# A change to a kernel

A Trainium2 kernel in raw Bass. Each change is traced through the code before it is run; then its result is given, and at the end why.

## The inputs

The reference program's inputs, by name, type and shape:

~~~text
x: float32 [32, 64, 512]
ctx_4096: float32 [32, 64, 512]
g_xattn: float32 [1]
g_ffn: float32 [1]
L0_xattn_Wq: float32 [4096, 512]
L0_xattn_Wk: float32 [1024, 512]
L0_xattn_Wv: float32 [1024, 512]
L0_xattn_Wd: float32 [512, 4096]
L0_ffn_qweight: int32 [512, 384]
L0_ffn_weight_scale: float32 [512, 1]
L0_ffn_weight_zero_point: float32 [512, 1]
L0_ffn_bias: float32 [512]
~~~

## The kernel

This version passes the check below. Parts that the changes do not touch are left out, as marked.

~~~python
from contextlib import ExitStack
import concourse.bass as bass
from concourse import mybir
F32 = mybir.dt.float32
F16 = mybir.dt.float16
I32 = mybir.dt.int32
ALU = mybir.AluOpType
ACT = mybir.ActivationFunctionType
AX = mybir.AxisListType
P = 128
B, S, D = 32, 64, 512
HEADS, GROUPS, DK = 32, 8, 128
HPG = HEADS // GROUPS
KC = D // P
TOKENS = B * S
BT = 512
BLOCKS = TOKENS // BT
TILES = BT // P
BPB = BT // S
# ... lines 20 to 26 stand in the diff
Q_SCALE = 2.0 ** -15
K_SCALE = 2.0 ** -20
P_SCALE = 2.0 ** 10
# ... lines 30 to 35 left out
def build(nc, x, ctxT, wqT, wkT, wvT, wdT, g_x, g_f, qw, w_scale, w_zero, bias, out):
    with ExitStack() as stack:
        def sb(name, shape, dt=F32):
            return stack.enter_context(nc.sbuf_tensor(name, shape, dt))
        def bank(name):
            return stack.enter_context(nc.psum_tensor(name, [P, BT], F32))
        def sem(name):
            return stack.enter_context(nc.semaphore(name))
        xacc = sb("xacc", [P, BLOCKS * TILES, D])
        xT = sb("xT", [P, 2, KC, TOKENS], F16)
        cT = sb("cT", [P, 2, KC, TOKENS], F16)
        raw_q = sb("raw_q", [P, HPG, KC, DK])
        raw_k = sb("raw_k", [P, KC, DK])
        raw_v = sb("raw_v", [P, KC, DK])
        raw_d = sb("raw_d", [P, HPG, D])
        wq = sb("wq", [P, 2, HPG, KC, DK], F16)
        wk = sb("wk", [P, 2, KC, DK], F16)
        wv = sb("wv", [P, 2, KC, DK], F16)
        wd = sb("wd", [P, 2, HPG, D], F16)
        q = sb("q", [P, 2, BPB, HPG, S], F16)
        k = sb("k", [P, 2, BT], F16)
        v_nat = sb("v_nat", [P, TILES, 2, DK], F16)
        v_dup = sb("v_dup", [P, 2, BPB, 2, DK], F16)
        sc = sb("sc", [P, PAIRS, BPB, S])
        pr = sb("pr", [P, PAIRS, BPB, 2, S], F16)
        pT = sb("pT", [P, BPB, HPG, S], F16)
        att = sb("att", [P, 2, HPG, BT], F16)
        shared = sb("shared", [P, 4096])
        c_raw = shared[:, :].rearrange("p (s n) -> p s n", s=2)
        ff_raw = shared[:, 0:1536].bitcast(I32).rearrange("p (c n) -> p c n", c=3)
# ... lines 66 to 74 stand in the diff
        row_sum = sb("row_sum", [P, PAIRS, BPB])
        row_inv = sb("row_inv", [P, PAIRS, BPB])
        gates = sb("gates", [P, 2])
        tg = sb("tg", [P, 2])
        tgy = sb("tgy", [P, 1])
        w_max = sb("w_max", [P, 4])
        w_all = sb("w_all", [P, 4])
        w_grd = sb("w_grd", [P, 4])
        w_pow = sb("w_pow", [P, 4])
        w_inv = sb("w_inv", [P, 4])
        w_mul = sb("w_mul", [P, 4])
# ... lines 86 to 94 left out
        c_mul = sb("c_mul", [P, BLOCKS])
        bn = sb("bn", [P, TILES, 6])
        mv = sb("mv", [P, TILES, 2])
# ... lines 98 to 100 left out
        rstd = sb("rstd", [P, TILES])
        x_sum = sb("x_sum", [P, BLOCKS * TILES])
        pa = [bank("pa0"), bank("pa1")]
        py = [bank("py0"), bank("py1")]
# ... lines 105 to 114 stand in the diff
        stored = sem("stored")
        const_0 = sem("const_0")
        const_ok = sem("const_ok")
        tanh_ok = sem("tanh_ok")
        tgy_ok = sem("tgy_ok")
        w_max_ok = sem("w_max_ok")
        w_max_seen = sem("w_max_seen")
        w_red_ok = sem("w_red_ok")
        w_grd_ok = sem("w_grd_ok")
        w_pow_ok = sem("w_pow_ok")
        w_inv_ok = sem("w_inv_ok")
        w_mul_ok = sem("w_mul_ok")
# ... lines 127 to 130 left out
        wk_hi, wk_lo = sem("wk_hi"), sem("wk_lo")
        wv_hi, wv_lo = sem("wv_hi"), sem("wv_lo")
        wd_hi, wd_lo = sem("wd_hi"), sem("wd_lo")
# ... lines 134 to 139 stand in the diff
        xn_ok = sem("xn_ok")
        x_hi, x_lo = sem("x_hi"), sem("x_lo")
        xT_mm = sem("xT_mm")
# ... lines 143 to 155 left out
        pT_mm, pT_ok = sem("pT_mm"), sem("pT_ok")
        av_mm, av_hi, av_lo = sem("av_mm"), sem("av_hi"), sem("av_lo")
        y_mm, y_ok = sem("y_mm"), sem("y_ok")
# ... lines 159 to 165 stand in the diff
        def groups(eng, step):
            for tb in range(BLOCKS):
                step(0, tb, True, False)
            with eng.Fori(1, GROUPS - 1) as g:
                for tb in range(BLOCKS):
                    step(g, tb, False, False)
            for tb in range(BLOCKS):
# ... lines 173 to 178 stand in the diff
        @block.sync
        def _(sp):
            def load_x(tb):
# ... lines 182 to 194 stand in the diff
                sp.wait_ge(v_hi, m + 1)
                sp.wait_ge(v_lo, m + 1)
                for half in range(2):
# ... lines 198 to 205 stand in the diff
            load_ctx(0)
            load_x(1)
            load_ctx(1)
            load_x(2)
            load_x(3)
            duplicate_v(0, 0)
            load_ctx(2)
            def step(g, tb, first, last):
                _, tbm, m = following(g, tb)
                if first and tb == 1:
                    load_ctx(3)
                if not last and tb == 0:
                    sp.wait_ge(wq_hi, 4 * (g + 1))
                    sp.wait_ge(wq_lo, 4 * (g + 1))
                    sp.wait_ge(wk_hi, g + 1)
# ... lines 221 to 233 stand in the diff
                    sp.dma_start(ff_rows[:, BIAS_ROW, :], bias.partition_broadcast(P)).then_inc(ff_ld, 16)
                if last and tb > 1:
                    store(tb - 2)
                if not (last and tb == BLOCKS - 1):
# ... lines 238 to 244 stand in the diff
            store(BLOCKS - 1)
            sp.wait_ge(stored, 16 * BLOCKS * TILES)
        @block.gpsimd
        def _(pool):
# ... lines 249 to 251 left out
            pool.affine_select(out=ident[:, :], in_=ident[:, :], compare_op=ALU.not_equal, fill=1.0, base=0,
                               pattern=[[-1, P]], channel_multiplier=1).then_inc(const_ok, 1)
            for half in range(2):
                pool.wait_ge(const_ok, half + 1)
                rows = mask[half * S:(half + 1) * S, 0, :]
                pool.affine_select(out=rows, in_=rows, compare_op=ALU.is_ge, fill=MASKED, base=0,
                                   pattern=[[-1, S]], channel_multiplier=1).then_inc(const_ok, 1)
            def reduce_ctx(tb):
# ... lines 260 to 281 stand in the diff
                for t in range(tb * TILES, (tb + 1) * TILES):
                    if t == 0:
                        pool.wait_ge(row_ok, 3)
                    pool.wait_ge(xn_ok, BLOCKS * TILES + t + 1)
                    pool.tensor_tensor(xacc[:, t, :], xacc[:, t, :], ff_rows[:, BIAS_ROW, :],
                                       ALU.add).then_inc(xb_ok, 1)
# ... lines 288 to 290 left out
        def _(act):
            def split_ctx(tb):
                act.wait_ge(c_ld[tb], 16)
# ... lines 294 to 306 stand in the diff
            def split_wd(g):
                wait(act, y_mm, 16 * g)
                for h in range(HPG):
                    act.activation(wd[:, HI, h, :], raw_d[:, h, :], ACT.Copy, scale=w_mul[:, 3:4]).then_inc(wd_hi, 1)
            def q_part(m, h):
                act.wait_ge(q_mm, 4 * m + h + 1)
                act.activation(q[:, HI, :, h, :], pa[h % 2][:, :].rearrange("p (b s) -> p b s", b=BPB), ACT.Copy,
                               scale=Q_SCALE).then_inc(q_hi, 1)
            def k_part(m):
                act.wait_ge(k_mm, m + 1)
                act.activation(k[:, HI, :], pa[0][:, :], ACT.Copy, scale=K_SCALE).then_inc(k_hi, 1)
            def v_part(m, par):
                act.wait_ge(v_mm, m + 1)
                wait(act, v_dup_ld[1 - par], 32 * (m + par))
                act.activation(v_nat[:, :, HI, :], pa[1][:, :].rearrange("p (t n) -> p t n", t=TILES), ACT.Copy,
# ... lines 322 to 329 stand in the diff
                at = t % (BLOCKS * TILES) * P
                act.copy(xT[:, :, :, at:at + P],
                         av[t % 2][:, :].bitcast(F16).rearrange("p (c k n) -> p c k n", c=2, k=KC)).then_inc(xT_ok, 1)
# ... lines 333 to 335 left out
            def p_part(n, p):
                act.wait_ge(norm_ok, 2 * n + p + 1)
                act.copy(pr[:, p, :, HI, :], sc[:, p, :, :]).then_inc(p_hi, 1)
            def p_transposed(n, p):
                act.wait_ge(pT_mm, 2 * n + p + 1)
                act.copy(pT[:, :, 2 * p:2 * p + 2, :],
                         pp[:, :].bitcast(F16).rearrange("p (b e s) -> p b e s", b=BPB, e=2)).then_inc(pT_ok, 1)
            def av_part(n, j):
                act.wait_ge(av_mm, 4 * n + j + 1)
                for bb in range(2):
                    at = (2 * j + bb) * S
                    last = act.activation(att[:, HI, :, at:at + S],
# ... lines 348 to 360 stand in the diff
                        split_wq(g, h)
# ... lines 362 to 387 stand in the diff
                ahead = not (last and tb == BLOCKS - 1)
                reweigh = tb == 2 and not last
                ln = (tb + 2) * TILES if first and tb < 2 else (BLOCKS + tb - 1) * TILES if last and tb > 0 else None
                if ahead:
                    q_part(m, 0)
                exp(n, 0)
                if tb == 0:
                    if not first:
                        act.wait_ge(wd_ld, 16 * (g + 1))
                    split_wd(g)
                if ahead:
# ... lines 399 to 409 stand in the diff
                if ahead:
# ... lines 411 to 434 stand in the diff
                dve.wait_ge(red_ok, count)
                dve.tensor_scalar(guarded[:, cols], raw[:, cols], 1e-30, None, ALU.max).then_inc(grd_ok, 1)
                dve.wait_ge(grd_ok, count)
                dve.tensor_scalar(pow2[:, cols].bitcast(I32), guarded[:, cols].bitcast(I32), EXPONENT, None,
                                  ALU.bitwise_and).then_inc(pow_ok, 1)
                dve.wait_ge(pow_ok, count)
                dve.reciprocal(inverse[:, cols], pow2[:, cols]).then_inc(inv_ok_, 1)
                dve.wait_ge(inv_ok_, count)
                dve.tensor_scalar(factor[:, cols], inverse[:, cols], W_SCALE, None, ALU.mult).then_inc(mul_ok, 1)
            def ctx_max(tb):
# ... lines 445 to 464 stand in the diff
                                         raw_d[:, :, :].rearrange("p h n -> p (h n)"))):
                    if i not in which:
                        continue
                    if i == 3:
# ... lines 469 to 481 stand in the diff
                    dve.tensor_copy(w_now[:, :], w_prod[:, :]).then_inc(w_now_ok, 1)
                    dve.wait_ge(w_now_ok, g + 1)
                dve.tensor_scalar(f_score[:, cols], c_pow[:, cols], w_now[:, 0:1], SCORE_UNSCALE,
                                  ALU.mult, ALU.mult).then_inc(f_ok, 1)
                wait(dve, y_ok, 16 * g)
                dve.tensor_scalar(f_y[:, cols], c_pow[:, cols], w_now[:, 1:2], tgy[:, 0:1],
                                  ALU.mult, ALU.mult).then_inc(f_ok, 1)
                dve.wait_ge(f_ok, count)
            def lo_part(out, in0, scale, hi, done):
                dve.scalar_tensor_tensor(out=out, in0=in0, scalar=scale, in1=hi,
                                         op0=ALU.mult, op1=ALU.subtract).then_inc(done, 1)
            def split_wq(g, h):
                dve.wait_ge(wq_hi, 4 * g + h + 1)
                lo_part(wq[:, LO, h, :, :], raw_q[:, h, :, :], w_mul[:, 0:1], wq[:, HI, h, :, :], wq_lo)
# ... lines 496 to 505 left out
            def q_part(m, h):
                dve.wait_ge(q_hi, 4 * m + h + 1)
                lo_part(q[:, LO, :, h, :], pa[h % 2][:, :].rearrange("p (b s) -> p b s", b=BPB), Q_SCALE,
                        q[:, HI, :, h, :], q_lo)
# ... lines 510 to 516 left out
            def scores(n, tb, p):
                dve.wait_ge(s_mm, 2 * n + p + 1)
                dve.scalar_tensor_tensor(out=sc[:, p, :, :], in0=ps[:, :].rearrange("p (b s) -> p b s", b=BPB),
                                         scalar=f_score[:, tb:tb + 1], in1=mask[:, :, :].to_broadcast([P, BPB, S]),
                                         op0=ALU.mult, op1=ALU.add).then_inc(s_masked, 1)
# ... lines 522 to 524 left out
                dve.tensor_tensor(sc[:, p, :, :], sc[:, p, :, :],
                                  row_max[:, p, :].unsqueeze(2).to_broadcast([P, BPB, S]),
                                  ALU.subtract).then_inc(shifted, 1)
            def normalise(n, p):
                dve.wait_ge(exp_ok, 2 * n + p + 1)
                dve.tensor_reduce(row_sum[:, p, :], sc[:, p, :, :], AX.X, ALU.add).then_inc(sum_ok, 1)
# ... lines 531 to 533 left out
                dve.scalar_tensor_tensor(out=sc[:, p, :, :], in0=sc[:, p, :, :], scalar=P_SCALE,
                                         in1=row_inv[:, p, :].unsqueeze(2).to_broadcast([P, BPB, S]),
                                         op0=ALU.mult, op1=ALU.mult).then_inc(norm_ok, 1)
            def p_part(n, p):
                dve.wait_ge(p_hi, 2 * n + p + 1)
                dve.tensor_tensor(pr[:, p, :, LO, :], sc[:, p, :, :], pr[:, p, :, HI, :],
                                  ALU.subtract).then_inc(p_lo, 1)
            def av_part(n, j):
                dve.wait_ge(av_hi, 4 * n + j + 1)
                for bb in range(2):
                    at = (2 * j + bb) * S
                    last = dve.scalar_tensor_tensor(
                        out=att[:, LO, :, at:at + S],
                        in0=av[j % 2][:, bb * 256:(bb + 1) * 256].rearrange("p (h s) -> p h s", h=HPG),
                        scalar=AV_SCALE, in1=att[:, HI, :, at:at + S], op0=ALU.mult, op1=ALU.subtract)
                last.then_inc(av_lo, 1)
            def y_part(n, tb, j):
                dve.wait_ge(y_mm, 4 * n + j + 1)
# ... lines 552 to 565 stand in the diff
                dve.wait_ge(mv_ok, TILES * (call + 1))
                count = 13 * call
                def chained(ins):
                    nonlocal count
                    count += 1
                    ins.then_inc(rs_ok, 1)
                    dve.wait_ge(rs_ok, count)
                chained(dve.tensor_scalar(var_e[:, :], mv[:, :, 1], LN_EPS, None, ALU.add))
                chained(dve.tensor_scalar(rs[:, 4, :].bitcast(I32), var_e[:, :].bitcast(I32), 1, None,
                                          ALU.logical_shift_right))
                chained(dve.tensor_scalar(rs[:, 0, :].bitcast(I32), rs[:, 4, :].bitcast(I32), -1.0, float(RSQRT_MAGIC),
                                          ALU.mult, ALU.add))
                for i in range(3):
                    y = rs[:, i, :]
                    chained(dve.tensor_tensor(rs_t[:, 0, :], y, y, ALU.mult))
                    chained(dve.scalar_tensor_tensor(out=rs_t[:, 1, :], in0=rs_t[:, 0, :], scalar=-0.5, in1=var_e[:, :],
                                                     op0=ALU.mult, op1=ALU.mult))
# ... lines 583 to 596 stand in the diff
                for j, (word, shift) in enumerate(((0, 0), (0, 6), (1, 0), (2, 0))):
                    dve.tensor_scalar(xn[:, j % 2, :].bitcast(I32), ff_raw[:, word, :], shift, 63,
                                      ALU.logical_shift_right, ALU.bitwise_and).then_inc(ffw_int, 1)
                    dve.wait_ge(ffw_int, j + 1)
                    dve.tensor_copy(ff_w[:, j, :], xn[:, j % 2, :].bitcast(I32)).then_inc(ffw_ok, 1)
                dve.tensor_scalar(ff_rows[:, ZERO_ROW, :], ff_rows[:, ZERO_ROW, :], -1.0, None,
                                  ALU.mult).then_inc(row_ok, 1)
                dve.tensor_scalar(ff_rows[:, SCALE_ROW, :], ff_rows[:, SCALE_ROW, :], tg[:, 1:2], 1.0 / XN_SCALE,
# ... lines 605 to 644 stand in the diff
                ahead = not (last and tb == BLOCKS - 1)
                reweigh = tb == 2 and not last
                ln = (tb + 2) * TILES if first and tb < 2 else (BLOCKS + tb - 1) * TILES if last and tb > 0 else None
                if first:
                    if tb == 0:
                        dve.wait_ge(const_ok, 3)
                    unscale(g, slice(tb, tb + 1), 2 * (tb + 1))
                elif tb == 0:
                    unscale(g, slice(0, BLOCKS), 2 * BLOCKS + 2 * g)
                scores(n, tb, 0)
                if ahead:
                    q_part(m, 0)
                scores(n, tb, 1)
# ... lines 658 to 700 stand in the diff
                            split_wq(g + 1, 2 * j)
                            split_wq(g + 1, 2 * j + 1)
# ... lines 703 to 716 stand in the diff
            def product(out, stationary, moving, count):
                for i in range(count):
                    for a, b in PASSES:
                        last = pe.matmul(out, stationary(a, i), moving(b, i),
                                         start=(i == 0 and (a, b) == PASSES[0]),
                                         stop=(i == count - 1 and (a, b) == PASSES[-1]))
                return last
            def q_unit(gm, tbm, m, h, in_first):
                pe.wait_ge(wq_hi, 4 * gm + h + 1)
                pe.wait_ge(wq_lo, 4 * gm + h + 1)
                if h == 0:
                    if in_first:
                        pe.wait_ge(xT_ok, TILES * (tbm + 1))
                    wait(pe, k_hi, m)
                    wait(pe, k_lo, m)
                elif h == 1:
                    wait(pe, v_hi, m)
                    wait(pe, v_lo, m)
# ... lines 735 to 737 left out
                product(pa[h % 2][:, :], lambda a, i: wq[:, a, h, i, :], lambda b, i: xT[:, b, i, toks(tbm)],
                        KC).then_inc(q_mm, 1)
            def k_unit(gm, tbm, m, in_first):
                pe.wait_ge(wk_hi, gm + 1)
# ... lines 742 to 748 stand in the diff
                        KC).then_inc(k_mm, 1)
            def v_unit(gm, tbm, m, tiles):
# ... lines 751 to 755 left out
                for t in tiles:
                    at = tbm * BT + t * P
                    last = product(pa[1][:, t * P:(t + 1) * P], lambda a, i: cT[:, a, i, at:at + P],
                                   lambda b, i: wv[:, b, i, :], KC)
                if TILES - 1 in tiles:
                    last.then_inc(v_mm, 1)
            def score_unit(n, p):
# ... lines 763 to 767 left out
                wait(pe, s_masked, 2 * n + p)
# ... lines 769 to 775 left out
            def p_transpose(n, p):
                pe.wait_ge(p_hi, 2 * n + p + 1)
                pe.wait_ge(p_lo, 2 * n + p + 1)
                wait(pe, pT_ok, 2 * n + p)
# ... lines 780 to 784 left out
            def av_unit(n, par, j):
# ... lines 786 to 788 left out
                wait(pe, av_hi, 4 * n + j - 1)
                wait(pe, av_lo, 4 * n + j - 1)
# ... lines 791 to 797 left out
            def y_unit(g, n, j):
# ... lines 799 to 803 left out
                wait(pe, y_ok, 4 * n + j - 1)
                product(py[j % 2][:, :], lambda a, h: att[:, a, h, j * P:(j + 1) * P],
                        lambda b, h: wd[:, b, h, :], HPG).then_inc(y_mm, 1)
            def ln_transpose(t, av_before):
                pe.wait_ge(x_hi, t + 1)
                pe.wait_ge(x_lo, t + 1)
                wait(pe, xT_ok, t - 1)
                wait(pe, av_hi, av_before)
                wait(pe, av_lo, av_before)
                bank16 = av[t % 2][:, :].bitcast(F16)
# ... lines 814 to 822 stand in the diff
            def ffn_unit(t, y_before):
                if t == 0:
                    pe.wait_ge(ffw_ok, 4)
                pe.wait_ge(xT_ok, BLOCKS * TILES + t + 1)
                if t % TILES < 2:
                    pe.wait_ge(y_ok, y_before)
                wait(pe, f_zero, t - 1)
                for i in range(KC):
                    for a in (HI, LO):
                        last = pe.matmul(py[t % 2][:, :], xT[:, a, i, t * P:(t + 1) * P], ff_w[:, i, :],
                                         start=(i == 0 and a == HI), stop=(i == KC - 1 and a == LO))
# ... lines 834 to 845 left out
            def step(g, tb, first, last):
                n = 4 * g + tb
                gm, tbm, m = following(g, tb)
                ahead = not (last and tb == BLOCKS - 1)
                in_first = first and tbm > 0
                ln = (tb + 2) * TILES if first and tb < 2 else (BLOCKS + tb - 1) * TILES if last and tb > 0 else None
# ... lines 852 to 878 left out
                if ffn:
                    pe.wait_ge(f_zero, (tb - 1) * TILES)
# ... lines 881 to 927 left out
~~~

## The check

Each version is built for the chip and then run in the instruction-level simulator with its race detector on. The run must end, and the outputs must be finite and agree with the reference within bounds. A version can fail by a data race, a semaphore race, a deadlock, NaN or inf, wrong values, a read of memory that it has not written, or a refusal by the build. The simulator fills memory that was never written with NaN and refuses most reads of bytes that still belong to an earlier tile. The race detector takes semaphore waits and drains, with what follows from them, as order. Queue order serves between TensorE's matmuls and transposes, except in the row-tile case below; on another engine it does not order a compute instruction's write after an earlier compute instruction's read, whatever the distance. It also counts as data races, when nothing orders them, two engines on one PSUM bank and 32-partition quadrant, reads included; two matmuls from different row tiles of one tiling mode into one bank and quadrant; and two Pool instructions in which different Q7 cores both read or both write the same 16 partitions, the cores being counted from each operand's start partition. A wait on an engine's compute instruction covers its earlier compute instructions. Most reads of SBUF or PSUM bytes last written under another tensor's name are refused, padding included.

## Change 1, to the kernel above

~~~diff
--- before.py
+++ after.py
@@ -20,7 +20,8 @@
 PAIRS = HPG // 2
 HI, LO = 0, 1
 PASSES = ((HI, HI), (HI, LO), (LO, HI))
-UNITS = 10
+SLOTS = 3
+FFN_POOL_TILES = 2 * TILES
 LN_EPS = 1e-5
 XN_SCALE = 2.0 ** 8
 W_SCALE = 2.0 ** 12
@@ -66,9 +67,9 @@
         ff_w = shared[:, 1536:2560].bitcast(F16).rearrange("p (j n) -> p j n", j=4)
         ff_rows = shared[:, 2560:4096].rearrange("p (r n) -> p r n", r=3)
         ZERO_ROW, SCALE_ROW, BIAS_ROW = range(3)
-        xn = sb("xn", [P, 2, D])
-        xs = sb("xs", [P, 2, D])
-        xh = sb("xh", [P, 2, 2, D], F16)
+        xn = sb("xn", [P, SLOTS, D])
+        xh = sb("xh", [P, SLOTS, 2, D], F16)
+        xs = [raw_k[:, :, :].rearrange("p k n -> p (k n)"), raw_v[:, :, :].rearrange("p k n -> p (k n)")]
         ident = sb("ident", [P, P], F16)
         mask = sb("mask", [P, 1, S])
         row_max = sb("row_max", [P, PAIRS, BPB])
@@ -105,10 +106,12 @@
         av = [bank("av0"), bank("av1")]
         ps = bank("ps")
         pp = bank("pp")
+        x0_ld = [sem(f"x0_ld{i}") for i in range(TILES)]
         x_ld = [sem(f"x_ld{i}") for i in range(BLOCKS)]
         c_ld = [sem(f"c_ld{i}") for i in range(BLOCKS)]
         g_ld = sem("g_ld")
-        wqkv_ld = sem("wqkv_ld")
+        wq_ld = sem("wq_ld")
+        wkv_ld = sem("wkv_ld")
         wd_ld = sem("wd_ld")
         ff_ld = sem("ff_ld")
         v_dup_ld = [sem("v_dup_ld0"), sem("v_dup_ld1")]
@@ -134,6 +137,7 @@
         c_max_ok, c_red_ok, c_grd_ok, c_pow_ok, c_inv_ok, c_mul_ok = [
             sem(s) for s in ("c_max_ok", "c_red_ok", "c_grd_ok", "c_pow_ok", "c_inv_ok", "c_mul_ok")]
         c_hi, c_lo = sem("c_hi"), sem("c_lo")
+        c_scaled = sem("c_scaled")
         bn_ok = sem("bn_ok")
         mv_ok = sem("mv_ok")
         rs_ok = sem("rs_ok")
@@ -159,7 +163,8 @@
         ffw_int, ffw_ok = sem("ffw_int"), sem("ffw_ok")
         row_ok = sem("row_ok")
         f_mm = sem("f_mm")
-        f_zero, f_scaled, xb_ok, f_out = sem("f_zero"), sem("f_scaled"), sem("xb_ok"), sem("f_out")
+        f_zero, f_scaled, xb_ok = sem("f_zero"), sem("f_scaled"), sem("xb_ok")
+        out_pool, out_dve = sem("out_pool"), sem("out_dve")
         def wait(eng, s, count):
             if not isinstance(count, int) or count > 0:
                 eng.wait_ge(s, count)
@@ -173,6 +178,8 @@
                 step(GROUPS - 1, tb, False, True)
         def following(g, tb):
             return (g, tb + 1, 4 * g + tb + 1) if tb + 1 < BLOCKS else (g + 1, 0, 4 * g + BLOCKS)
+        def scales(g):
+            return g + 2
         def toks(tb):
             return slice(tb * BT, (tb + 1) * BT)
         block = stack.enter_context(nc.Block())
@@ -182,13 +189,14 @@
                 sp.dma_start(xacc[:, tb * TILES:(tb + 1) * TILES, :],
                              x[tb * TILES:(tb + 1) * TILES].rearrange("t p d -> p t d")).then_inc(x_ld[tb], 16)
             def load_ctx(tb):
-                wait(sp, c_hi, tb - 1)
-                wait(sp, c_lo, tb - 1)
+                wait(sp, c_scaled, tb - 1)
+                wait(sp, c_lo, 4 * (tb - 1))
                 sp.dma_start(c_raw[:, tb % 2, :], ctxT[tb]).then_inc(c_ld[tb], 16)
-            def load_qkv(g):
-                sp.dma_start(raw_k[:, :, :], wkT[g].rearrange("p (k n) -> p k n", k=KC)).then_inc(wqkv_ld, 16)
-                sp.dma_start(raw_q[:, :, :, :], wqT[g].rearrange("p (h k n) -> p h k n", h=HPG, k=KC)).then_inc(wqkv_ld, 16)
-                sp.dma_start(raw_v[:, :, :], wvT[g].rearrange("p (k n) -> p k n", k=KC)).then_inc(wqkv_ld, 16)
+            def load_q(g):
+                sp.dma_start(raw_q[:, :, :, :], wqT[g].rearrange("p (h k n) -> p h k n", h=HPG, k=KC)).then_inc(wq_ld, 16)
+            def load_kv(g):
+                sp.dma_start(raw_k[:, :, :], wkT[g].rearrange("p (k n) -> p k n", k=KC)).then_inc(wkv_ld, 16)
+                sp.dma_start(raw_v[:, :, :], wvT[g].rearrange("p (k n) -> p k n", k=KC)).then_inc(wkv_ld, 16)
             def load_d(g):
                 sp.dma_start(raw_d[:, :, :], wdT[g].rearrange("p (h n) -> p h n", h=HPG)).then_inc(wd_ld, 16)
             def duplicate_v(m, par):
@@ -198,8 +206,10 @@
                     for src in range(2):
                         sp.dma_start(v_dup[half * S:(half + 1) * S, par, src::2, :, :],
                                      v_nat[src * S:(src + 1) * S, :, :, :]).then_inc(v_dup_ld[par], 16)
-            load_x(0)
-            load_qkv(0)
+            load_q(0)
+            for t in range(TILES):
+                sp.dma_start(xacc[:, t, :], x[t]).then_inc(x0_ld[t], 16)
+            load_kv(0)
             load_d(0)
             sp.dma_start(gates[:, 0:1], g_x.partition_broadcast(P)).then_inc(g_ld, 16)
             sp.dma_start(gates[:, 1:2], g_f.partition_broadcast(P)).then_inc(g_ld, 16)
@@ -221,13 +231,14 @@
                     sp.wait_ge(wk_lo, g + 1)
                     sp.wait_ge(wv_hi, g + 1)
                     sp.wait_ge(wv_lo, g + 1)
-                    load_qkv(g + 1)
+                    load_q(g + 1)
+                    load_kv(g + 1)
                     sp.wait_ge(wd_hi, 4 * (g + 1))
                     sp.wait_ge(wd_lo, 4 * (g + 1))
                     load_d(g + 1)
                 if last and tb == 0:
-                    sp.wait_ge(c_hi, BLOCKS)
-                    sp.wait_ge(c_lo, BLOCKS)
+                    sp.wait_ge(c_scaled, BLOCKS)
+                    sp.wait_ge(c_lo, 4 * BLOCKS)
                     sp.dma_start(ff_raw, qw.rearrange("c p n -> p c n")).then_inc(ff_ld, 16)
                     sp.dma_start(ff_rows[:, ZERO_ROW, :], w_zero.partition_broadcast(P)).then_inc(ff_ld, 16)
                     sp.dma_start(ff_rows[:, SCALE_ROW, :], w_scale.partition_broadcast(P)).then_inc(ff_ld, 16)
@@ -238,7 +249,10 @@
                     duplicate_v(m, tbm % 2)
             def store(tb):
                 for t in range(tb * TILES, (tb + 1) * TILES):
-                    sp.wait_ge(f_out, t + 1)
+                    if t < FFN_POOL_TILES:
+                        sp.wait_ge(out_pool, t + 1)
+                    else:
+                        sp.wait_ge(out_dve, t - FFN_POOL_TILES + 1)
                     sp.dma_start(out[t], xacc[:, t, :]).then_inc(stored, 16)
             groups(sp, step)
             store(BLOCKS - 2)
@@ -260,22 +274,57 @@
                 pool.wait_ge(c_max_ok, tb + 1)
                 pool.partition_all_reduce(c_all[:, tb:tb + 1], c_max[:, tb:tb + 1], P,
                                           bass.bass_isa.ReduceOp.max).then_inc(c_red_ok, 1)
-            def reduce_w(g):
-                pool.wait_ge(w_max_ok, 4 * (g + 1))
+            def reduce_w(maxima, cols):
+                pool.wait_ge(w_max_ok, maxima)
                 pool.sem_inc(w_max_seen, 1)
-                pool.partition_all_reduce(w_all[:, :], w_max[:, :], P,
+                pool.partition_all_reduce(w_all[:, cols], w_max[:, cols], P,
                                           bass.bass_isa.ReduceOp.max).then_inc(w_red_ok, 1)
+            def ctx_lo(tb):
+                pool.wait_ge(c_hi, tb + 1)
+                pool.wait_ge(c_scaled, tb + 1)
+                for kc in range(KC):
+                    pool.tensor_tensor(cT[:, LO, kc, toks(tb)], c_raw[:, tb % 2, kc * BT:(kc + 1) * BT],
+                                       cT[:, HI, kc, toks(tb)], ALU.subtract).then_inc(c_lo, 1)
+            def ln_lo(t):
+                pool.wait_ge(x_hi, t + 1)
+                pool.tensor_tensor(xh[:, t % SLOTS, LO, :], xn[:, t % SLOTS, :], xh[:, t % SLOTS, HI, :],
+                                   ALU.subtract).then_inc(x_lo, 1)
             pool.wait_ge(const_ok, 3)
-            reduce_w(0)
+            reduce_w(1, slice(0, 1))
             pool.wait_ge(w_red_ok, 1)
+            for t in range(3):
+                ln_lo(t)
+            pool.wait_ge(x_lo, 3)
+            reduce_w(4, slice(1, 4))
+            pool.wait_ge(w_red_ok, 2)
+            ln_lo(3)
+            pool.wait_ge(x_lo, 4)
             reduce_ctx(0)
             pool.wait_ge(c_red_ok, 1)
+            ctx_lo(0)
+            for t in range(TILES, 2 * TILES):
+                ln_lo(t)
+            pool.wait_ge(x_lo, 2 * TILES)
             reduce_ctx(1)
             def step(g, tb, first, last):
-                if first and tb in (1, 2):
-                    reduce_ctx(tb + 1)
-                if not last and tb == (2 if first else 1):
-                    reduce_w(g + 1)
+                if first and tb < 3:
+                    if tb > 0:
+                        pool.wait_ge(x_lo, (tb + 1) * TILES)
+                        reduce_ctx(tb + 1)
+                    pool.wait_ge(c_red_ok, tb + 2)
+                    ctx_lo(tb + 1)
+                if first and tb < 2:
+                    for t in range(TILES):
+                        ln_lo((tb + 2) * TILES + t)
+                if not last and tb == 1:
+                    if first:
+                        pool.wait_ge(x_lo, BLOCKS * TILES)
+                    reduce_w(4 * (g + 2), slice(0, 4))
+                if last and tb > 1:
+                    for t in range((tb - 2) * TILES, (tb - 1) * TILES):
+                        pool.wait_ge(xb_ok, t + 1)
+                        pool.wait_ge(f_scaled, t + 1)
+                        pool.tensor_tensor(xacc[:, t, :], xacc[:, t, :], xs[t % 2], ALU.add).then_inc(out_pool, 1)
                 if last and tb > 0:
                     residual(tb - 1)
             def residual(tb):
@@ -294,13 +343,15 @@
                 act.wait_ge(c_mul_ok, tb + 1)
                 act.activation(cT[:, HI, :, toks(tb)], c_raw[:, tb % 2, :].rearrange("p (k n) -> p k n", k=KC),
                                ACT.Copy, scale=c_mul[:, tb:tb + 1]).then_inc(c_hi, 1)
+                act.activation(c_raw[:, tb % 2, :], c_raw[:, tb % 2, :], ACT.Copy,
+                               scale=c_mul[:, tb:tb + 1]).then_inc(c_scaled, 1)
             def split_wq(g, h):
                 if h == 0:
-                    act.wait_ge(w_mul_ok, g + 1)
+                    act.wait_ge(w_mul_ok, scales(g) if not isinstance(g, int) or g > 0 else 1)
                 act.activation(wq[:, HI, h, :, :], raw_q[:, h, :, :], ACT.Copy,
                                scale=w_mul[:, 0:1]).then_inc(wq_hi, 1)
             def split_wk(g):
-                act.wait_ge(w_mul_ok, g + 1)
+                act.wait_ge(w_mul_ok, scales(g))
                 act.activation(wk[:, HI, :, :], raw_k[:, :, :], ACT.Copy, scale=w_mul[:, 1:2]).then_inc(wk_hi, 1)
             def split_wv(g):
                 act.activation(wv[:, HI, :, :], raw_v[:, :, :], ACT.Copy, scale=w_mul[:, 2:3]).then_inc(wv_hi, 1)
@@ -322,8 +373,8 @@
                                scale=K_SCALE).then_inc(v_hi, 1)
             def ln_hi(t, summed):
                 act.wait_ge(xn_ok, t + 1)
-                wait(act, xT_mm, t - 1)
-                act.activation(xh[:, t % 2, HI, :], xn[:, t % 2, :], ACT.Copy,
+                wait(act, xT_mm, t - SLOTS + 1)
+                act.activation(xh[:, t % SLOTS, HI, :], xn[:, t % SLOTS, :], ACT.Copy,
                                accum_out=x_sum[:, t - BLOCKS * TILES:t - BLOCKS * TILES + 1] if summed else None).then_inc(x_hi, 1)
             def ln_out(t):
                 act.wait_ge(xT_mm, t + 1)
@@ -348,13 +399,6 @@
                                           av[j % 2][:, bb * 256:(bb + 1) * 256].rearrange("p (h s) -> p h s", h=HPG),
                                           ACT.Copy, scale=AV_SCALE)
                 last.then_inc(av_hi, 1)
-            def block_tiles(tb, base, summed):
-                t0 = base + tb * TILES
-                ln_hi(t0, summed)
-                for t in range(t0 + 1, t0 + TILES):
-                    ln_hi(t, summed)
-                    ln_out(t - 1)
-                ln_out(t0 + TILES - 1)
             def next_weights(g, part):
                 if part == 0:
                     for h in range(HPG):
@@ -362,26 +406,34 @@
                 else:
                     split_wk(g)
                     split_wv(g)
-            block_tiles(0, 0, False)
+            def flow(t0, summed, i):
+                kind, t = ((ln_hi, 0), (ln_hi, 1), (ln_hi, 2), (ln_out, 0), (ln_hi, 3), (ln_out, 1), (ln_out, 2),
+                           (ln_out, 3))[i]
+                if kind is ln_hi:
+                    ln_hi(t0 + t, summed)
+                else:
+                    ln_out(t0 + t)
+            next_weights(0, 0)
+            for i in range(8):
+                flow(0, False, i)
             act.wait_ge(g_ld, 32)
             act.activation(tg[:, :], gates[:, :], ACT.Tanh).then_inc(tanh_ok, 1)
-            next_weights(0, 0)
             next_weights(0, 1)
             split_ctx(0)
             q_part(0, 0)
             q_part(0, 1)
-            ln_hi(TILES, False)
+            flow(TILES, False, 0)
+            flow(TILES, False, 1)
             q_part(0, 2)
-            ln_hi(TILES + 1, False)
-            ln_out(TILES)
+            flow(TILES, False, 2)
+            flow(TILES, False, 3)
             q_part(0, 3)
-            ln_hi(TILES + 2, False)
-            ln_out(TILES + 1)
+            flow(TILES, False, 4)
+            flow(TILES, False, 5)
             k_part(0)
-            ln_hi(TILES + 3, False)
-            ln_out(TILES + 2)
+            flow(TILES, False, 6)
             v_part(0, 0)
-            ln_out(TILES + 3)
+            flow(TILES, False, 7)
             def step(g, tb, first, last):
                 n = 4 * g + tb
                 gm, tbm, m = following(g, tb)
@@ -399,11 +451,11 @@
                     q_part(m, 1)
                 p_part(n, 0)
                 exp(n, 1)
+                if first and tb < 3:
+                    split_ctx(tb + 1)
                 if ahead:
                     q_part(m, 2)
                 p_part(n, 1)
-                if first and tb < 3:
-                    split_ctx(tb + 1)
                 if ahead:
                     q_part(m, 3)
                 p_transposed(n, 0)
@@ -411,24 +463,27 @@
                     k_part(m)
                 p_transposed(n, 1)
                 av_part(n, 0)
+                if ln is not None:
+                    flow(ln, last, 0)
                 av_part(n, 1)
+                if ln is not None:
+                    flow(ln, last, 1)
                 if ahead:
                     v_part(m, tbm % 2)
+                if ln is not None:
+                    flow(ln, last, 2)
                 av_part(n, 2)
                 if reweigh:
                     next_weights(g + 1, 0)
-                if ln is not None:
-                    ln_hi(ln, last)
                 av_part(n, 3)
                 if reweigh:
                     next_weights(g + 1, 1)
                 if ln is not None:
-                    for t in range(ln + 1, ln + TILES):
-                        ln_hi(t, last)
-                        ln_out(t - 1)
-                    ln_out(ln + TILES - 1)
+                    for i in range(3, 8):
+                        flow(ln, last, i)
             groups(act, step)
-            block_tiles(BLOCKS - 1, BLOCKS * TILES, True)
+            for i in range(8):
+                flow((2 * BLOCKS - 1) * TILES, True, i)
         @block.vector
         def _(dve):
             def power_of_two(raw, guarded, pow2, inverse, factor, cols, red_ok, grd_ok, pow_ok, inv_ok_, mul_ok, count):
@@ -445,20 +500,14 @@
                 dve.wait_ge(c_ld[tb], 16)
                 dve.tensor_reduce(c_max[:, tb:tb + 1], c_raw[:, tb % 2, :], AX.X, ALU.max,
                                   apply_absolute_value=True).then_inc(c_max_ok, 1)
-            def ctx_lo(tb):
+            def ctx_scale(tb):
                 power_of_two(c_all, c_grd, c_pow, c_inv, c_mul, slice(tb, tb + 1),
                              c_red_ok, c_grd_ok, c_pow_ok, c_inv_ok, c_mul_ok, tb + 1)
-                dve.wait_ge(c_mul_ok, tb + 1)
-                dve.wait_ge(c_hi, tb + 1)
-                for kc in range(KC):
-                    last = dve.scalar_tensor_tensor(out=cT[:, LO, kc, toks(tb)],
-                                                    in0=c_raw[:, tb % 2, kc * BT:(kc + 1) * BT],
-                                                    scalar=c_mul[:, tb:tb + 1], in1=cT[:, HI, kc, toks(tb)],
-                                                    op0=ALU.mult, op1=ALU.subtract)
-                last.then_inc(c_lo, 1)
             def weight_max(g, which):
                 if 0 in which:
-                    dve.wait_ge(wqkv_ld, 48 * (g + 1))
+                    dve.wait_ge(wq_ld, 16 * (g + 1))
+                if 1 in which:
+                    dve.wait_ge(wkv_ld, 32 * (g + 1))
                 for i, raw in enumerate((raw_q[:, :, :, :].rearrange("p h k n -> p (h k n)"),
                                          raw_k[:, :, :].rearrange("p k n -> p (k n)"),
                                          raw_v[:, :, :].rearrange("p k n -> p (k n)"),
@@ -469,13 +518,14 @@
                         dve.wait_ge(wd_ld, 16 * (g + 1))
                     dve.tensor_reduce(w_max[:, i:i + 1], raw, AX.X, ALU.max,
                                       apply_absolute_value=True).then_inc(w_max_ok, 1)
-            def weight_scale(g):
-                power_of_two(w_all, w_grd, w_pow, w_inv, w_mul, slice(0, 4),
-                             w_red_ok, w_grd_ok, w_pow_ok, w_inv_ok, w_mul_ok, g + 1)
+            def weight_scale(g, cols, count):
+                power_of_two(w_all, w_grd, w_pow, w_inv, w_mul, cols,
+                             w_red_ok, w_grd_ok, w_pow_ok, w_inv_ok, w_mul_ok, count)
+            def weight_products(g, count):
                 for i in range(2):
                     dve.tensor_tensor(w_prod[:, i:i + 1], w_pow[:, 2 * i:2 * i + 1], w_pow[:, 2 * i + 1:2 * i + 2],
                                       ALU.mult).then_inc(w_prod_ok, 1)
-                dve.wait_ge(w_mul_ok, g + 1)
+                dve.wait_ge(w_mul_ok, count)
             def unscale(g, cols, count):
                 if cols.start == 0:
                     dve.wait_ge(w_prod_ok, 2 * (g + 1))
@@ -552,14 +602,16 @@
                 t = tb * TILES + j
                 dve.scalar_tensor_tensor(out=xacc[:, t, :], in0=py[j % 2][:, :], scalar=f_y[:, tb:tb + 1],
                                          in1=xacc[:, t, :], op0=ALU.mult, op1=ALU.add).then_inc(y_ok, 1)
+            def ln_bn(tb, t, second):
+                if second:
+                    dve.wait_ge(y_ok, 4 * (BLOCKS * (GROUPS - 1) + tb) + t + 1)
+                elif tb == 0:
+                    dve.wait_ge(x0_ld[t], 16)
+                else:
+                    dve.wait_ge(x_ld[tb], 16)
+                dve.bn_stats(bn[:, t, :], xacc[:, tb * TILES + t, :]).then_inc(bn_ok, 1)
             def ln_stats(tb, second):
                 call = tb + (BLOCKS if second else 0)
-                if second:
-                    dve.wait_ge(y_ok, 4 * (BLOCKS * (GROUPS - 1) + tb + 1))
-                else:
-                    dve.wait_ge(x_ld[tb], 16)
-                for t in range(TILES):
-                    dve.bn_stats(bn[:, t, :], xacc[:, tb * TILES + t, :]).then_inc(bn_ok, 1)
                 for t in range(TILES):
                     dve.wait_ge(bn_ok, TILES * call + t + 1)
                     dve.bn_aggr(mv[:, t, :], bn[:, t, :]).then_inc(mv_ok, 1)
@@ -583,14 +635,15 @@
                     chained(dve.scalar_tensor_tensor(out=rs[:, i + 1, :], in0=rs_t[:, 1, :], scalar=1.5, in1=y,
                                                      op0=ALU.add, op1=ALU.mult))
                 chained(dve.tensor_scalar(rstd[:, :], rs[:, 3, :], XN_SCALE, None, ALU.mult))
-            def ln_tile(t):
-                wait(dve, x_hi, t - 1)
+            def ln_norm(t):
+                wait(dve, x_lo, t - SLOTS + 1)
                 at = t % TILES
-                dve.tensor_scalar(xn[:, t % 2, :], xacc[:, t % (BLOCKS * TILES), :], mv[:, at, 0:1], rstd[:, at:at + 1],
-                                  ALU.subtract, ALU.mult).then_inc(xn_ok, 1)
+                dve.tensor_scalar(xn[:, t % SLOTS, :], xacc[:, t % (BLOCKS * TILES), :], mv[:, at, 0:1],
+                                  rstd[:, at:at + 1], ALU.subtract, ALU.mult).then_inc(xn_ok, 1)
+            def ln_lo(t):
+                dve.wait_ge(x_hi, t + 1)
                 dve.wait_ge(xn_ok, t + 1)
-                dve.wait_ge(x_hi, t + 1)
-                dve.tensor_tensor(xh[:, t % 2, LO, :], xn[:, t % 2, :], xh[:, t % 2, HI, :],
+                dve.tensor_tensor(xh[:, t % SLOTS, LO, :], xn[:, t % SLOTS, :], xh[:, t % SLOTS, HI, :],
                                   ALU.subtract).then_inc(x_lo, 1)
             def ffn_weights():
                 dve.wait_ge(ff_ld, 64)
@@ -605,40 +658,56 @@
                                   ALU.mult, ALU.mult).then_inc(row_ok, 1)
                 dve.tensor_scalar(ff_rows[:, BIAS_ROW, :], ff_rows[:, BIAS_ROW, :], tg[:, 1:2], None,
                                   ALU.mult).then_inc(row_ok, 1)
-            def ffn_out(t):
+            def ffn_scaled(t):
+                wait(dve, out_pool, min(t - 1, FFN_POOL_TILES))
                 dve.wait_ge(f_mm, t + 1)
-                dve.scalar_tensor_tensor(out=xs[:, t % 2, :], in0=ff_rows[:, ZERO_ROW, :],
-                                         scalar=x_sum[:, t:t + 1],
+                dve.scalar_tensor_tensor(out=xs[t % 2], in0=ff_rows[:, ZERO_ROW, :], scalar=x_sum[:, t:t + 1],
                                          in1=py[t % 2][:, :], op0=ALU.mult, op1=ALU.add).then_inc(f_zero, 1)
                 dve.wait_ge(f_zero, t + 1)
-                dve.tensor_tensor(xs[:, t % 2, :], xs[:, t % 2, :], ff_rows[:, SCALE_ROW, :],
-                                  ALU.mult).then_inc(f_scaled, 1)
+                dve.tensor_tensor(xs[t % 2], xs[t % 2], ff_rows[:, SCALE_ROW, :], ALU.mult).then_inc(f_scaled, 1)
+            def ffn_out(t):
+                ffn_scaled(t)
                 dve.wait_ge(f_scaled, t + 1)
                 dve.wait_ge(xb_ok, t + 1)
-                dve.tensor_tensor(xacc[:, t, :], xacc[:, t, :], xs[:, t % 2, :], ALU.add).then_inc(f_out, 1)
+                dve.tensor_tensor(xacc[:, t, :], xacc[:, t, :], xs[t % 2], ALU.add).then_inc(out_dve, 1)
+            weight_max(0, (0,))
+            ln_bn(0, 0, False)
+            ln_bn(0, 1, False)
+            weight_scale(0, slice(0, 1), 1)
+            ln_bn(0, 2, False)
+            ln_bn(0, 3, False)
             ln_stats(0, False)
+            for t in range(SLOTS):
+                ln_norm(t)
+            weight_max(0, (1, 2))
+            ln_norm(SLOTS)
+            split_wq(0, 0)
+            weight_max(0, (3,))
+            ctx_max(0)
+            split_wq(0, 1)
+            weight_scale(0, slice(1, 4), 2)
+            weight_products(0, 2)
+            split_wq(0, 2)
+            split_wq(0, 3)
+            ctx_scale(0)
             for t in range(TILES):
-                ln_tile(t)
-            weight_max(0, range(4))
-            ctx_max(0)
-            weight_scale(0)
-            for h in range(HPG):
-                split_wq(0, h)
+                ln_bn(1, t, False)
             split_wk(0)
             split_wv(0)
-            ctx_lo(0)
+            q_part(0, 0)
+            ln_stats(1, False)
+            q_part(0, 1)
+            for t in range(SLOTS):
+                ln_norm(TILES + t)
+            q_part(0, 2)
             dve.wait_ge(tanh_ok, 1)
             dve.tensor_scalar(tgy[:, :], tg[:, 0:1], Y_UNSCALE, None, ALU.mult).then_inc(tgy_ok, 1)
             dve.wait_ge(tgy_ok, 1)
-            q_part(0, 0)
-            ln_stats(1, False)
-            for h in range(1, HPG):
-                q_part(0, h)
-                ln_tile(TILES + h - 1)
+            q_part(0, 3)
+            ln_norm(TILES + SLOTS)
+            ctx_max(1)
             k_part(0)
-            ln_tile(2 * TILES - 1)
             v_part(0)
-            ctx_max(1)
             def step(g, tb, first, last):
                 n = 4 * g + tb
                 gm, tbm, m = following(g, tb)
@@ -658,43 +727,54 @@
                 normalise(n, 0)
                 if ahead:
                     q_part(m, 1)
+                if first and tb < 3:
+                    ctx_scale(tb + 1)
                 p_part(n, 0)
-                if first and tb in (1, 2):
-                    ctx_max(tb + 1)
                 normalise(n, 1)
                 if ahead:
                     q_part(m, 2)
                 p_part(n, 1)
-                if first and tb < 3:
-                    ctx_lo(tb + 1)
-                if reweigh and not first:
-                    weight_scale(g + 1)
+                if reweigh:
+                    weight_scale(g + 1, slice(0, 4), scales(g + 1))
+                    weight_products(g + 1, scales(g + 1))
                 if last and tb > 1:
+                    for t in range((tb - 2) * TILES, (tb - 1) * TILES):
+                        ffn_scaled(t)
+                if ln is not None:
                     for t in range(TILES):
-                        ffn_out((tb - 2) * TILES + t)
+                        ln_bn(ln // TILES % BLOCKS, t, last)
                 if ahead:
                     q_part(m, 3)
                 if tb == 0:
                     split_wd(g)
                 if ahead:
                     k_part(m)
-                if reweigh and first:
-                    weight_max(g + 1, range(4))
                 if ln is not None:
                     ln_stats(ln // TILES % BLOCKS, last)
+                    for t in range(SLOTS):
+                        ln_norm(ln + t)
+                low = ln is not None and last
                 av_part(n, 0)
+                if low:
+                    ln_lo(ln)
                 av_part(n, 1)
+                if low:
+                    ln_lo(ln + 1)
                 if ahead:
                     v_part(m)
-                if reweigh and first:
-                    weight_scale(g + 1)
+                if low:
+                    ln_lo(ln + 2)
                 for j in range(TILES):
-                    if ln is not None:
-                        ln_tile(ln + j)
                     y_part(n, tb, j)
+                    if last and tb == BLOCKS - 1:
+                        ln_bn(tb, j, True)
                     if j < 2:
                         av_part(n, j + 2)
-                    if tb == 1 and not first and not last:
+                    if ln is not None and j == 0:
+                        ln_norm(ln + SLOTS)
+                    if low and j == 1:
+                        ln_lo(ln + 3)
+                    if tb == 1 and not last:
                         weight_max(g + 1, ((0,), (1, 2), (3,), ())[j])
                     if reweigh:
                         if j < 2:
@@ -703,14 +783,21 @@
                         elif j == 2:
                             split_wk(g + 1)
                             split_wv(g + 1)
+                    if first and tb < 2 and j == 2:
+                        ctx_max(tb + 2)
                 if last and tb == 0:
                     ffn_weights()
             groups(dve, step)
             ln_stats(BLOCKS - 1, True)
-            for t in range((BLOCKS - 1) * TILES, BLOCKS * TILES):
-                ln_tile(BLOCKS * TILES + t)
+            t0 = (BLOCKS - 1) * TILES
+            for t in range(SLOTS):
+                ln_norm(BLOCKS * TILES + t0 + t)
+            for t in range(t0, t0 + TILES):
+                ln_lo(BLOCKS * TILES + t)
+                if t == t0:
+                    ln_norm(BLOCKS * TILES + t0 + SLOTS)
                 ffn_out(t - TILES)
-            for t in range((BLOCKS - 1) * TILES, BLOCKS * TILES):
+            for t in range(t0, t0 + TILES):
                 ffn_out(t)
         @block.tensor
         def _(pe):
@@ -742,7 +829,7 @@
                 pe.wait_ge(wk_lo, gm + 1)
                 if in_first:
                     pe.wait_ge(c_hi, tbm + 1)
-                    pe.wait_ge(c_lo, tbm + 1)
+                    pe.wait_ge(c_lo, 4 * (tbm + 1))
                 pe.wait_ge(q_hi, 4 * m + 3)
                 pe.wait_ge(q_lo, 4 * m + 3)
                 product(pa[0][:, :], lambda a, i: wk[:, a, i, :], lambda b, i: cT[:, b, i, toks(tbm)],
@@ -814,9 +901,9 @@
                 for c in (HI, LO):
                     for i in range(KC):
                         if t < BLOCKS * TILES:
-                            part = xh[:, t % 2, c, i * P:(i + 1) * P]
+                            part = xh[:, t % SLOTS, c, i * P:(i + 1) * P]
                         else:
-                            part = xh[:, t % 2, c, :].rearrange("p (i j) -> p j i", j=KC)[:, i, :]
+                            part = xh[:, t % SLOTS, c, :].rearrange("p (i j) -> p j i", j=KC)[:, i, :]
                         at = (c * KC + i) * P
                         last = pe.transpose(bank16[:, at:at + P], part, ident[:, :])
                 last.then_inc(xT_mm, 1)
~~~

### Trace

1. Hunks in order.
 - Constants: `SLOTS = 3`, `FFN_POOL_TILES = 8`; `UNITS` goes.
 - Buffers: `xn` and `xh` get three slots; `xs` becomes views of `raw_k` and `raw_v`.
 - Semaphores: `x0_ld` per tile; `wq_ld` and `wkv_ld` replace `wqkv_ld`; `c_scaled`, `out_pool` and `out_dve` are new.
 - `scales(g) = g + 2`.
 - Sync: loads split and reordered; `load_ctx` waits on `c_scaled` and on four `c_lo` per block; `store` waits on two semaphores.
 - Pool: `reduce_w` takes columns; `ctx_lo`, `ln_lo` and output adds are added.
 - ACT: `split_ctx` gains an in-place scaling of `c_raw`; the layer-norm order becomes `flow`.
 - DVE: `ctx_scale` replaces `ctx_lo`; `weight_scale` is split; `ln_bn`, `ln_norm`, `ln_lo` and `ffn_scaled` replace older helpers.
 - PE: `c_lo` counts by four; `xh` is indexed by `t % SLOTS`.

2. Space. `xn` grows by 2048 bytes a partition (2 to 3 slots of 512 fp32), `xh` by 2048 bytes, and `xs` frees 4096. The net is zero.

3. Weight counts. The first reduction waits `w_max_ok >= 1` after `weight_max(0, (0,))`; the second waits 4 after columns 1 to 3. `weight_scale` then uses counts 1 and 2. For group 1, `4 * (g + 2)` is 8 at g = 0, and `scales(1)` is 3, the third reduction. For group 7 it is 32 maxima and count 9. ACT's `split_wq(0, 0)` waits 1 and `split_wk(0)` waits 2. DVE reads `w_mul[:, 0:1]` in `split_wq(0, 0)` only after `wq_hi >= 1`, and ACT raised that after `w_mul_ok >= 1`. The counts agree.

4. Does rewriting `w_mul` at tb = 2 overtake an earlier read? `split_wd(g)` read column 3 at tb = 0 and `split_wk(g)` column 1 before that. The k unit waits `wk_lo`, and DVE has since waited on results downstream of it. The printed part of `y_unit` does not show its `wd_lo` wait, so that leg stays undecided by `y_unit`'s printed lines.

5. `xn` and `xh` slots. `ln_norm(3)` writes slot 0 after `wait(dve, x_lo, 1)`, so Pool's `ln_lo(0)` is done; that instruction waited `x_hi >= 1`, so ACT's read is done too. `ln_hi(3)` writes `xh` slot 0 after `xT_mm >= 1`. Pool's `ln_lo(3)` follows `x_hi >= 4`, which carries the same transpose. In the second pass t = 16 waits `x_lo >= 14`, and DVE is the writer of `x_lo` from 17 on, while Pool wrote 1 to 16. DVE's `ln_lo(16)` waits `x_hi >= 17`. Slot reuse is covered.

6. Context path, ACT side. `split_ctx(0)` now issues, back to back:
 - `act.activation(cT[:, HI, :, toks(tb)], c_raw[:, tb % 2, :]...)` with `.then_inc(c_hi, 1)`;
 - `act.activation(c_raw[:, tb % 2, :], c_raw[:, tb % 2, :], ...)` with `.then_inc(c_scaled, 1)`.
 For tb = 0 the first reads all 2048 fp32 elements of `c_raw` slot 0 in each partition, and the second writes the same 2048. The question is what orders that write after the first instruction's read.

7. The waits ahead of the pair are `act.wait_ge(c_ld[tb], 16)` and `act.wait_ge(c_mul_ok, tb + 1)`. Both precede the first activation, so neither can cover it. No line stands between the two activations: the hunk prints them as neighbours. A wait `c_hi >= tb + 1` exists on Pool in `ctx_lo` and on PE in `k_unit`, but neither feeds anything ACT waits on before the second activation. The check states that queue order on an engine other than TensorE does not order a write after an earlier read. The Trainium skill's PSUM page calls the ScalarE queue strict FIFO, which is issue order; its Bass-independent VectorE page likewise warns that running in sequence on one engine is not a visibility guarantee without a semaphore. Under the stated check, the read and the write overlap and are unordered.

8. Does a later wait or the operand shapes excuse the pair? The in-place operand of the second activation covers its own bytes exactly, so that instruction alone is harmless. The conflict is between two instructions. For tb = 1 the same pair acts on slot 1, for tb = 2 on slot 0 again, for tb = 3 on slot 1: four occurrences, on every schedule. Elsewhere such pairs carry a wait: `ffn_scaled` has `dve.wait_ge(f_zero, t + 1)` before rewriting `xs`, and `ffn_weights` waits `ffw_int`, whose later instruction covers the earlier copy's read. The gap stays open here.

9. Other users of `c_raw`. DVE's `ctx_max` read precedes `c_max_ok`, the Pool reduction and `c_mul_ok`, so ACT's write follows it. Pool's `ctx_lo` waits `c_hi` and `c_scaled`. `load_ctx(2)` waits `c_scaled >= 1` and `c_lo >= 4`, so slot 0 is free. These close.

10. `xs` over `raw_k`/`raw_v`. `ffn_scaled(0)` writes `raw_k` in the last group after `f_mm >= 1`; PE passed `wk_lo >= 8` for the last weights long before that matmul, so both reads are done. No load for group 8 exists. Tile 2 waits `out_pool >= 1`, which Pool raises in the last step's tb = 2 after `xb_ok` and `f_scaled`; DVE is not ahead of anything Pool needs there. For tile 9 and on, `ffn_out` waits `f_scaled` of the previous tile, which covers the add two tiles back. No cycle appears.

11. Pool neighbours. At first-group tb = 1, `pool.wait_ge(x_lo, 8)` is already met, so `reduce_ctx(2)` can start with `ln_lo(9..11)` in flight; at tb = 2, `reduce_ctx(3)` can follow `reduce_w(8, ...)` unawaited. Their bytes are disjoint and every operand starts at partition 0, so cores line up by the counting the check uses. This is no certain fault.

12. Weighing. The counts, slots and aliases traced above hold, and no deadlock is visible. The ACT pair on `c_raw` has no wait between a read and a later overlapping write; it is met in the preamble at `split_ctx(0)` on every schedule. The values would probably be right, so the forecast is a report from the race detector: a data race.

Verdict before the run: it fails with a data race (chance of passing: 6 in 100).

### Result

The version passed the check.

## Why change 1 passed

A near version failed with a data race:

~~~text
RaceCondition: Single-core race (core 0)
READ(xacc) without proper synchronization with prior op WRITE(xacc) which is Pool instruction #75, but this READ is only synchronized with Pool instructions through #73.
Prior Instruction I-355 :  PL TensorTensor wait:S[xn_ok]>=17 out=[dt.float32@xacc_set:[[8192, 128], [1, 512]]] in=[dt.float32@xacc_set:[[8192, 128], [1, 512]], dt.float32@shared_set+3584:[[4096, 128], [1, 512]]] op=AluOpType.add  update:S[xb_ok]++1
[cut]
~~~

From that version to this one:

~~~diff
--- before.py
+++ after.py
@@ -323,4 +323,5 @@
                 if last and tb > 1:
                     for t in range((tb - 2) * TILES, (tb - 1) * TILES):
+                        pool.wait_ge(xb_ok, t + 1)
                         pool.wait_ge(f_scaled, t + 1)
                         pool.tensor_tensor(xacc[:, t, :], xacc[:, t, :], xs[t % 2], ALU.add).then_inc(out_pool, 1)
~~~

The new Pool add on `xacc` is where the near version broke. In the last group `residual` adds the bias row into `xacc[:, t, :]` on Pool and raises `xb_ok`; one step later Pool reads that tile again for `out_pool`. Both are Pool instructions, and queue order gives the read nothing.

`pool.wait_ge(xb_ok, t + 1)` supplies the order. The near version lacked only that line. Its message names I-355, Pool instruction #75, an `xacc` add waiting `xn_ok>=17` and raising `xb_ok`: tile 0's residual add. A read was synchronised only through #73. The message cuts the reader; it is likely tile 0's `out_pool` add, since `f_scaled` alone does not follow that write. The rule comes from the message.

No cycle follows: `residual(0)` runs in the last group's tb = 1 and the adds for tiles 0 to 3 in tb = 2.

The pair in `split_ctx` on `c_raw` was not reported. The second activation reads the very bytes it overwrites, behind the first in ScalarE's strict FIFO. Likely the detector lets that later read stand for the earlier one; no message shows this, and the chip was not run.

The trace in hindsight. Steps 7, 8 and 12 went wrong; step 6 only describes the pair, and correctly. Step 7 took the unwaited pair ending in `.then_inc(c_scaled, 1)` as a certain report. The wording of the check does support that, but step 8 dismissed the in-place operand in one sentence: the writer itself reads all 2048 elements it overwrites. The printed operands show this; whether the checker counts it is not printed, so certainty was unearned. Step 7 also leaned on the Trainium skill's VectorE warning, which concerns a read after a write, not a write after a read. Step 8's `ffn_scaled` example is likewise a read after a write: the instruction before its `f_zero` wait writes `xs` and does not read it.

Step 10 passed over the real risk, naming `xb_ok` only as part of a deadlock check. The same-engine write and read of `xacc`, with the wait between them, should have been traced.

A smaller slip: in step 10, tile 9 is covered by `out_pool >= 8`, since tile 7's add is Pool's; the `f_scaled` argument starts at tile 10.

To carry over. When an accumulation moves to the engine that wrote its input, check for a wait or an explicit drain that covers that write, as the wait on `xb_ok` does here. Treat an exact in-place rewrite after an earlier read on ScalarE as a doubtful case, not a certain race.
